# Transformer layer: normalisation, multi-head attention, shared and top-two routed experts

A Trainium2 kernel in raw Bass, and a series of changes to it. Each change is traced through the code, then its result is given.

The kernel keeps the activations in `resid`, normalises them in six groups, and projects keys, queries and values chunk by chunk with weights split into a high and a low part. It then runs 32 attention sweeps, in which TensorE issues 2,048 score groups and 1,024 value steps and the scalar engine makes one trip per group. The 55 expert units are woven between those steps: TensorE multiplies, the vector engine forms gates and products and adds outputs into `resid`, and GPSIMD scatters and gathers token rows. Each engine has its own instruction queue, and named semaphores with written-out counts order the queues against each other. Inside the vector queue, `link` makes an instruction's completion visible before the next one starts.

## The inputs

The reference program's inputs, by name, type and shape:

~~~text
L0_attn_x: float32 [1, 4096, 256]
L0_attn_Wq: float32 [256, 256]
L0_attn_Wk: float32 [256, 256]
L0_attn_Wv: float32 [256, 256]
L0_ffn_gate_w: float32 [8, 256]
L0_ffn_gate_b: float32 [8]
L0_ffn_w1: float32 [8, 256, 352]
L0_ffn_b1: float32 [8, 352]
L0_ffn_w3: float32 [8, 256, 352]
L0_ffn_b3: float32 [8, 352]
L0_ffn_w2: float32 [8, 352, 256]
L0_ffn_b2: float32 [8, 256]
L0_ffn_sw1: float32 [256, 352]
L0_ffn_sb1: float32 [352]
L0_ffn_sw3: float32 [256, 352]
L0_ffn_sb3: float32 [352]
L0_ffn_sw2: float32 [352, 256]
L0_ffn_sb2: float32 [256]
~~~

## The kernel

This version passes the check below. Parts that the changes do not touch are left out, as marked.

~~~python
import concourse.bass as bass
from concourse import mybir
from contextlib import ExitStack
T = 4096
D = 256
H = 16
HD = D // H
E = 8
NS = E + 1
F = 352
P = 128
EPS = 1e-5
NT = T // P
QC = 512
CH = 256
NCH = T // QC
TPC = QC // P
TPU = CH // P
DT = D // P
NJ = 2 * DT
NP_ = 2
SROW = 3 * HD
ROWS = SROW + NP_
SHIFT = 2 * HD
HALF = P // 2
ENERGY_SCALE = 1.0 / 16.0
BOUND_LIMIT = 40.0 * 16.0
SB = 3
NPB = 8
SETTLE = 10
QCH = 4
KB = 4
KTB = NT // KB
GS = 2 * NT
GH = 2 * GS
SWEEPS = 2 * H
VC = HD + 1
VW = 32
FT = [128, 128, 96]
VE = D + E
HEAD0_K = 8 * 16
HEAD_K = 4 * 16
HEAD_Q = 16 * 16
TOP = 2
ST = (TOP * T + E * (CH - 1)) // CH
SH = T // CH
UNITS = SH + ST
SA = 8
SZ = SA + ST
FIRST_VALUES = 12
FIRST_GROUPS = 2 * FIRST_VALUES + 3
UNIT_VALUES = 18
UNIT_GROUPS = 2 * UNIT_VALUES
TANH_AT = 39
JOINS = 5
SCATTERS = 3
LATE_LOADS = {0: 2, 1: 3, 3: 4, 6: 5, 11: 6, 16: 7}
BL = 32
NB_ = QC // BL
ROW_LOADS = 4
W13 = 2 * DT * F
W2C = 3 * D
GB = 3
GATHER_FROM = FIRST_GROUPS + SZ * UNIT_GROUPS + 24
GATHER_STEP = 3
X_LOADS = (0, 4, 8, 16, 24, NT)
WARM = 20
FIRST = NCH // 2
XRING = 4
PAIRS = NT // 2
SIDE_PAIR = 5
LATE_PAIR = 10
INNER = PAIRS - 2
LN_GROUPS = ((0, 4), (4, 8), (8, 12), (12, 16), (16, 24), (24, NT))
LN_LOAD = (0, 1, 2, 2, 3, 4)
def shared(u):
    return u < SA or SZ <= u < UNITS
def routed(u):
    return SA <= u < SZ
def width(u):
    return min(CH, BL * (SZ - u)) if routed(u) else CH
def part_of_tokens(u):
    return u if u < SA else u - ST
def unit_start(u):
    return FIRST_GROUPS + u * UNIT_GROUPS
def shared_loads(u):
    return sum(1 for v in range(u + 1) if shared(v) and v % 2 == u % 2)
def key_job(c):
    return 4 * c if c < FIRST else 4 * FIRST + DT * (c - FIRST)
def query_job(c):
    return 4 * c + DT if c < FIRST else 4 * FIRST + DT * c
# ... lines 92 to 97 left out
def late_bank(m):
    return 2 + m % 3
def score_buffer(turn, g):
    return (turn * GH + g) % SB
def prob_slot(g):
    return g % NPB
def layer_program(nc, x, wqT, wkT, wvT, gT, gate_b, w1, w3, w2, b13, b2, ident, hones, prefix, ones, steps_c, out):
# ... lines 105 to 109 left out
    ALU = mybir.AluOpType
    ACT = mybir.ActivationFunctionType
    AX = mybir.AxisListType.X
    ds = bass.ds
    ctx = ExitStack()
    with ctx:
        def sb(name, shape, dt):
            return ctx.enter_context(nc.sbuf_tensor(name, shape, dt))
        def sem(name):
            return ctx.enter_context(nc.semaphore(name))
        qk_parts = nc.dram_tensor("qk_parts", (NP_, 2 * D, T), f32, kind="Internal").ap()
        qshift_parts = nc.dram_tensor("qshift_parts", (NP_, H, T), f32, kind="Internal").ap()
        xnT_rows = nc.dram_tensor("xnT_rows", (D, T), f32, kind="Internal").ap()
        slot_x = nc.dram_tensor("slot_x", (ST * CH, D), f32, kind="Internal").ap()
        slot_y = nc.dram_tensor("slot_y", (ST * CH, D), f32, kind="Internal").ap()
# ... lines 125 to 158 left out
        with ExitStack() as fallback:
            q_every = fallback.enter_context(nc.sbuf_tensor("q_every", [P, T], f32r))
            q_tile = fallback.enter_context(nc.sbuf_tensor("q_tile", [P, P], f32r))
        with ExitStack() as front:
            first_cols = front.enter_context(nc.sbuf_tensor("first_cols", [P, 3072], f32))
            wqk_lo = front.enter_context(nc.sbuf_tensor("wqk_lo", [P, 2, DT, D], f32r))
            wqk_hi = front.enter_context(nc.sbuf_tensor("wqk_hi", [P, 2, DT, D], f32r))
            wvg_lo = front.enter_context(nc.sbuf_tensor("wvg_lo", [P, DT, VE], f32r))
            wvg_hi = front.enter_context(nc.sbuf_tensor("wvg_hi", [P, DT, VE], f32r))
# ... lines 168 to 171 left out
        with ExitStack() as stage:
            x_parts = stage.enter_context(nc.sbuf_tensor("x_parts", [P, XRING * 2 * DT * QC], f32r))
            part_a = stage.enter_context(nc.sbuf_tensor("part_a", [P, 2 * NP_ * DT * QC], f32))
            x_full = stage.enter_context(nc.sbuf_tensor("x_full", [P, 2 * DT * QC], f32))
            part_q = stage.enter_context(nc.sbuf_tensor("part_q", [P, NP_ * DT * QC], f32))
# ... lines 177 to 216 left out
        PS = ctx.enter_context(nc.psum_tensor("PS", [P, 8 * QC], f32))
        def bank(b, n=1):
            return PS[:, b * QC:(b + n) * QC]
# ... lines 220 to 335 left out
        N_CONST = 4
        N_CONST2 = 6
        def stored(c):
            return (c // 2 + 1) * (16 * NP_)
        F_BANK = 6
        O_BANK = 7
        def f_half(w):
            return PS[:, F_BANK * QC + w * CH:F_BANK * QC + (w + 1) * CH]
# ... lines 344 to 365 left out
        def _(sp):
            def load_x(i):
                lo, hi = X_LOADS[i], X_LOADS[i + 1]
                sp.dma_start(resid[:, lo:hi, :], x_v[:, lo:hi, :]).then_inc(s_x[i], 16)
            load_x(0)
            for w, src in enumerate((wqT, wkT)):
                sp.dma_start(wqk[:, w, :, :], src.rearrange("(t p) n -> p t n", p=P)).then_inc(s_const, 16)
            sp.dma_start(ident_sb[:, :], ident).then_inc(s_const, 16)
            load_x(1)
            sp.dma_start(hones_sb[:, :, :], hones).then_inc(s_const, 16)
            load_x(2)
            sp.dma_start(wvg[:, :, 0:D], wvT.rearrange("(t p) n -> p t n", p=P)).then_inc(s_const2, 16)
            sp.dma_start(wvg[:, :, D:VE], gT.rearrange("(t p) n -> p t n", p=P)).then_inc(s_const2, 16)
            load_x(3)
            load_x(4)
# ... lines 381 to 398 left out
            def store_keys(c):
                for s, ready in enumerate((s_hi, s_res)):
                    sp.wait_ge(ready, key_job(c) + DT)
                    sp.dma_start(store_v[s][:, DT:2 * DT, c * QC:(c + 1) * QC], key_part[c % 2][:, s, :, :].bitcast(f32)).then_inc(s_kst[c % 2], 16)
# ... lines 403 to 486 left out
            def next_queries(h, sweep):
                sp.wait_ge(s_scores, h * GH + (sweep + 1) * GS + sweep * SETTLE)
                load_q_rows(sp, h + 1, sweep, s_q[sweep])
                load_q_shift(sp, h + 1, sweep, s_q[sweep])
            def next_keys(h, i):
                sp.wait_ge(s_scores, h * GH + GS + 2 * KTB * (i + 1) + (SETTLE if i == KB - 1 else 0))
                load_k_rows(h + 1, i)
            def zero_rows(lo, hi):
                for i in range(lo, hi):
                    sp.wait_ge(s_scores, 10 + i)
                    sp.dma_start(slot_x[i * CH:(i + 1) * CH, :].rearrange("(p a) d -> p (a d)", p=P), zeros[:, :]).then_inc(s_zst, 16)
# ... lines 498 to 527 left out
            head_loads(H * GH)
            sp.wait_ge(s_resid, SH + SWEEPS - 2)
            for c in range(QCH):
                sp.wait_ge(s_used, (c + 1) * TPC)
                sp.dma_start(out_v[:, c * TPC:(c + 1) * TPC, :], resid[:, c * TPC:(c + 1) * TPC, :]).then_inc(s_out, 16)
            for c in range(QCH, NCH):
                sp.wait_ge(s_used, (c + 1) * TPC)
                sp.wait_ge(s_yc, SZ + 2 * (c - QCH) + 2)
                sp.dma_start(out_v[:, c * TPC:(c + 1) * TPC, 0:D - HD], resid[:, c * TPC:(c + 1) * TPC, 0:D - HD]).then_inc(s_out, 16)
            sp.wait_ge(s_resid, SH + SWEEPS)
            for c in range(QCH, NCH - 2):
                sp.dma_start(out_v[:, c * TPC:(c + 1) * TPC, D - HD:D], resid[:, c * TPC:(c + 1) * TPC, D - HD:D]).then_inc(s_out, 16)
            sp.wait_ge(s_out, 16 * (NCH + QCH))
        @block.tensor
        def _(pe):
# ... lines 543 to 556 left out
            def turn_xn(c):
# ... lines 558 to 561 left out
                if paired[0]:
                    pe.wait_ge(s_vc, min(paired[0], SIDE_PAIR))
                for dt in range(DT):
                    for t in range(TPC):
# ... lines 566 to 578 left out
                def moving(buf, dt):
                    return buf[:, dt, :] if w else buf[:, dt, :].rearrange("p (t j r) -> p j t r", t=TPC, j=QCH)
# ... lines 581 to 589 left out
            def keys(c, i):
                if c == 1 and i == 0:
                    pe.wait_ge(s_wl, 1)
                pe.wait_ge(s_res, key_job(c - 1) + i + 1)
                project(c, 1, i, 2 + i)
            def queries(c, i):
                pe.wait_ge(s_res, query_job(c - 1) + i + 1)
                project(c, 0, i, 4 + i)
# ... lines 598 to 617 left out
            def value_rows(n):
                if n == 0:
                    pe.wait_ge(s_vwl, 1)
                if n < SIDE_PAIR or n == LATE_PAIR:
                    pe.wait_ge(s_xt, DT * turned[0])
# ... lines 623 to 769 left out
            def up_both(u, j):
                if u >= UNITS:
                    return
                if j == 2 and u == 0:
                    pe.wait_ge(s_prc, 1)
                if j == 0 and u > 0:
                    pe.wait_ge(s_prod, 3 * u)
                if j == 0:
                    pe.wait_ge(s_w13, u + 1)
                    pe.wait_ge(s_xboth, u + 1)
                if j == 1 or (j == 2 and u == 0):
                    pe.wait_ge(s_prod, 3 * u + j)
                if j == 2 and u > 0:
                    pe.wait_ge(s_yc, u)
                up(u, j, 0)
                up(u, j, 1).then_inc(s_ab, 1)
            def down_tile(u, t):
                if u < 0 or t * P >= width(u):
                    return
                if t == 0:
                    if u + 1 < UNITS:
                        pe.wait_ge(s_prod, 3 * u + 5)
                    pe.wait_ge(s_w2, u + 1)
                    pe.wait_ge(s_hlo, u + 1)
                down(u, t)
            issued = [0, 0, 0]
            def next_scores(count):
                for n in range(issued[0], issued[0] + count):
                    if n < SB:
                        pe.wait_ge(s_vc, INNER)
                    if n >= SB:
                        pe.wait_ge(s_exp, n - SB + 1)
                        issued[2] = max(issued[2], n - SB + 1)
                    if n < H * GH:
                        scores(n // GH, n // GH, n % GH)
                issued[0] += count
            def next_values(count):
                for m in range(issued[1], issued[1] + count):
                    if issued[2] < 2 * m + 2:
                        pe.wait_ge(s_exp, 2 * m + 2)
                        issued[2] = 2 * m + 2
                    values(m // GS, m // NT % 2, m % NT)
                issued[1] += count
            def count_choices():
                pe.wait_ge(s_prod, 2)
# ... lines 815 to 818 left out
            def unit(u):
                next_scores(2)
                up_both(u, 0)
                next_scores(2)
                next_values(2)
                next_scores(3)
                up_both(u, 1)
                next_scores(2)
                next_values(2)
                next_scores(3)
                next_values(2)
                next_scores(3)
                next_values(2)
                next_scores(3)
                if u == 0:
                    count_choices()
                down_tile(u - 1, 0)
                down_tile(u - 1, 1)
                next_scores(3)
                next_values(2)
                next_scores(3)
                next_values(2)
                next_scores(3)
                up_both(u, 2)
                next_scores(2)
                next_values(2)
                next_scores(3)
                next_values(2)
                next_scores(3)
                next_values(2)
                next_scores(1)
            next_scores(SB)
            value_rows(INNER)
            next_scores(2)
            value_rows(INNER + 1)
            next_scores(2)
            pe.wait_ge(s_vin, 2)
            next_values(1)
            for n in range(2):
                next_scores(1)
                next_values(1)
            while issued[1] < FIRST_VALUES:
                next_scores(2)
                next_values(1)
            for u in range(UNITS):
                unit(u)
            for n in range(6):
                next_scores(2)
                next_values(1)
            down_tile(UNITS - 1, 0)
            down_tile(UNITS - 1, 1)
            while issued[1] < SWEEPS * NT:
                next_scores(2)
                next_values(1)
        @block.scalar
        def _(act):
            def root(g):
                lo, hi = LN_GROUPS[g]
                act.wait_ge(s_var, g + 1)
                nc.scalar.activation(ln_t[:, 1, lo:hi], ln_t[:, 0, lo:hi], ACT.Sqrt).then_inc(s_std, 1)
            def take_tokens(c):
                act.wait_ge(s_tr, c + 1)
                if c >= 2:
                    act.wait_ge(s_xd[c % 2], 16 * (c // 2))
                    act.wait_ge(s_xl, c - 1)
                for dt in range(DT):
                    nc.scalar.activation(xh[c % XRING][:, dt, :], bank(dt), ACT.Copy).then_inc(s_xh, 1)
                    nc.scalar.activation(xfull[:, c % 2, dt, :], bank(dt), ACT.Copy).then_inc(s_xt, 1)
# ... lines 887 to 892 left out
            def split_keys(c, i):
                if i == 0 and c >= 2:
                    act.wait_ge(s_kst[c % 2], stored(c - 2))
                if i == 0 and c:
                    act.wait_ge(s_nk, c)
                b = 2 + i
                act.wait_ge(s_qk, key_job(c) + i + 1)
                nc.scalar.activation(key_part[c % 2][:, 0, i, :], bank(b), ACT.Copy).then_inc(s_hi, 1)
                nc.scalar.activation(sq[:, 1, i, :], bank(b), ACT.Square).then_inc(s_sq, 1)
            def split_queries(c, i):
                if i == 0 and 2 <= c < 6:
                    act.wait_ge(s_qst[c % 2], stored(c - 2))
                if i == 0 and c == 6:
                    act.wait_ge(s_kst[1], stored(7))
                if i == 0 and c == 7:
                    act.wait_ge(s_kst[0], stored(6))
                if i == 0 and c:
                    act.wait_ge(s_nq, c)
                b = 4 + i if c < FIRST else late_bank((c - FIRST) * DT + i)
                act.wait_ge(s_qk, query_job(c) + i + 1)
                nc.scalar.activation(query_part[c][:, 0, i, :], bank(b), ACT.Copy).then_inc(s_hi, 1)
                nc.scalar.activation(sq[:, 0, i, :], bank(b), ACT.Square).then_inc(s_sq, 1)
            def keep_values(n):
                if n == 12:
                    act.wait_ge(s_qlate[0], 16 * NP_)
                act.wait_ge(s_v, n + 1)
                src = bank(pair_bank(n), 2).rearrange("p (i n) -> p i n", i=2)
                nc.scalar.activation(v_all[:, 2 * n:2 * n + 2, :], src[:, :, 0:VE], ACT.Copy).then_inc(s_vc, 1)
            root(0)
            take_first()
            root(1)
            act.wait_ge(s_const, 16 * N_CONST)
            nc.scalar.activation(wqk_hi[:, :, :, :], wqk, ACT.Copy).then_inc(s_wh, 1)
            split_keys(0, 0)
            split_keys(0, 1)
            take_tokens(1)
            split_queries(0, 0)
            split_queries(0, 1)
            root(2)
            act.wait_ge(s_const2, 16 * N_CONST2)
            nc.scalar.activation(wvg_hi[:, :, :], wvg, ACT.Copy).then_inc(s_vwh, 1)
            for c in range(1, FIRST):
                split_keys(c, 0)
                if c == 3:
                    root(4)
                split_keys(c, 1)
                if c > 1:
                    keep_values(2 * c - 3)
                split_queries(c, 0)
                take_tokens(c + 1)
                split_queries(c, 1)
                if c == 1:
                    root(3)
                keep_values(2 * c - 2)
            for c in range(FIRST, NCH):
                split_keys(c, 0)
                if c < NCH - 1:
                    take_tokens(c + 1)
                if c == FIRST:
                    keep_values(5)
                split_keys(c, 1)
                if c == FIRST:
                    root(5)
                    act.wait_ge(s_nq, FIRST)
                    nc.scalar.activation(qnorm[0:HALF, :], bank(6)[0:HALF, :], ACT.Sqrt).then_inc(s_qn, 1)
                keep_values(c + 2)
            split_queries(4, 0)
            split_queries(4, 1)
            split_queries(5, 0)
            split_queries(5, 1)
            act.wait_ge(s_kb, 1)
            nc.scalar.activation(kmax[:, 1:2], bank(7)[:, P:P + 1], ACT.Sqrt).then_inc(s_kroot, 1)
# ... lines 965 to 979 left out
            for h in range(H):
                for g in range(GH):
# ... lines 982 to 992 left out
                    u, place = divmod(h * GH + g - FIRST_GROUPS - TANH_AT, UNIT_GROUPS)
                    if place == 0 and 0 <= u < UNITS:
                        tanh(u)
            act.wait_ge(s_resid, SH + SWEEPS)
            for c in range(NCH - 2, NCH):
                nc.scalar.dma_start(out_v[:, c * TPC:(c + 1) * TPC, D - HD:D], resid[:, c * TPC:(c + 1) * TPC, D - HD:D]).then_inc(s_out, 16)
        @block.gpsimd
        def _(pool):
            nc.gpsimd.memset(hones_b[:, :, :], 0.0).then_inc(s_hb, 1)
            pool.wait_ge(s_xn, NCH - 1)
            nc.gpsimd.memset(v_head[:, :, :], 0.0).then_inc(s_ones, 1)
            pool.wait_ge(s_ones, 1)
            for r in range(2):
                nc.gpsimd.memset(k_stack[r * HALF + SHIFT:r * HALF + SHIFT + NP_, :].bitcast(f32), 1.0).then_inc(s_kone, 1)
                pool.wait_ge(s_kone, r + 1)
            nc.gpsimd.memset(v_head[:, :, HD:HD + 1], 1.0).then_inc(s_ones, 1)
            pool.wait_ge(s_ones, 2)
            for half in range(2):
                pool.wait_ge(s_qst[half], stored(FIRST - 2 + half))
            load_q_rows(nc.gpsimd, 0, 0, s_qfirst)
            store_shift(nc.gpsimd, 0)
            pool.wait_ge(s_sst[0], 16 * NP_)
            load_q_shift(nc.gpsimd, 0, 0, s_qfirst)
            pool.wait_ge(s_qlate[1], 16 * NP_)
            nc.gpsimd.memset(w2_raw[FT[2]:P, 2, :], 0.0).then_inc(s_wz, 1)
            pool.wait_ge(s_wz, 1)
            nc.gpsimd.memset(zeros[:, :], 0.0).then_inc(s_zero, 1)
            pool.wait_ge(s_zero, 1)
            def load_shared(u):
                if u >= 2:
                    pool.wait_ge(s_xboth, u - 1)
                nc.gpsimd.dma_start(slot_in[:, u % 2, :].rearrange("p (t n) -> p t n", t=DT),
                                    xnT_rows[:, part_of_tokens(u) * CH:(part_of_tokens(u) + 1) * CH].rearrange("(t p) n -> p t n", p=P)).then_inc(s_xin[u % 2], 16)
            def row_load(u):
                if u >= 2:
                    pool.wait_ge(s_scat[u % 2], 16 * TPU * TOP * (u // 2))
                rows = y_sb[:, u % 2, :].rearrange("p (t d) -> p t d", t=TPU)
                nc.gpsimd.dma_start(rows, x[0, u * CH:(u + 1) * CH, :].rearrange("(t p) d -> p t d", p=P)).then_inc(s_xs[u % 2], 16)
            def scatter(u):
                pool.wait_ge(s_scores, unit_start(1 + u // SCATTERS) + 4 + 10 * (u % SCATTERS))
                rows = y_sb[:, u % 2, :].rearrange("p (t d) -> p t d", t=TPU)
                pool.wait_ge(s_xs[u % 2], 16 * (u // 2 + 1))
                for t in range(TPU):
                    tile = u * TPU + t
                    last = nc.gpsimd.tensor_scalar(rows[:, t, :], rows[:, t, :], mv[:, tile, 0:1], rstd[:, tile:tile + 1],
                                                   ALU.subtract, ALU.mult)
                last.then_inc(s_xrow, 1)
                pool.wait_ge(s_xrow, u + 1)
                for t in range(TPU):
                    for k in range(TOP):
# ... lines 1043 to 1047 left out
            def store_y(u):
                pool.wait_ge(s_yc, u + 1)
                nc.gpsimd.dma_start(slot_y[(u - SA) * CH:(u - SA + 1) * CH, :].rearrange("(t p) d -> p t d", p=P),
                                    y_sb[:, u % 2, :].rearrange("p (t d) -> p t d", t=TPU)).then_inc(s_yst[u % 2], 16)
            for half in range(2):
                pool.wait_ge(s_xd[half], 16 * FIRST)
            load_shared(0)
            load_shared(1)
            for u in range(SZ + 1):
                if u + 2 < SA or u + 2 in (SZ, SZ + 1):
                    load_shared(u + 2)
                if u == 0:
                    pool.wait_ge(s_pos, 1)
                    row_load(0)
                    pool.wait_ge(s_zst, 16 * ST)
                for v in range(SCATTERS * u, min(SCATTERS * (u + 1), SH)):
                    scatter(v)
                if routed(u - 1):
                    store_y(u - 1)
            pool.wait_ge(s_yst[0], 16 * ((ST + 1) // 2))
            pool.wait_ge(s_yst[1], 16 * (ST // 2))
            for c in range(NT):
                b = c % GB
                if c in LATE_LOADS:
                    load_shared(SZ + LATE_LOADS[c])
                if c >= GB:
                    pool.wait_ge(s_used, c - GB + 1)
                for k in range(TOP):
                    pool.wait_ge(s_scores, GATHER_FROM + GATHER_STEP * (TOP * c + k))
                    nc.gpsimd.indirect_dma_start(
                        out=got[b][:, k, :], out_offset=None, in_=slot_y,
                        in_offset=bass.IndirectOffsetOnAxis(ap=pos[:, c, k:k + 1], axis=0)).then_inc(s_got[b], 16)
        @block.vector
        def _(dve):
            steps = [0]
            def link(ins):
                steps[0] += 1
                ins.then_inc(s_dve, 1)
                dve.wait_ge(s_dve, steps[0])
            V = nc.vector
            V.memset(o_t[:, :, :], 0.0).then_inc(s_warm, 1)
            def variances(g):
                lo, hi = LN_GROUPS[g]
                dve.wait_ge(s_x[LN_LOAD[g]], 16)
                for t in range(lo, hi):
                    last = V.bn_stats(stats[:, t, :], resid[:, t, :])
                link(last)
                for t in range(lo, hi):
                    last = V.bn_aggr(mv[:, t, :], stats[:, t, :])
                link(last)
                V.tensor_scalar(ln_t[:, 0, lo:hi], mv[:, lo:hi, 1], EPS, None, ALU.add).then_inc(s_var, 1)
            def deviations(g):
                lo, hi = LN_GROUPS[g]
                dve.wait_ge(s_var, g + 1)
                dve.wait_ge(s_std, g + 1)
                link(V.reciprocal(rstd[:, lo:hi], ln_t[:, 1, lo:hi]))
                link(V.tensor_tensor(ln_t[:, 2, lo:hi], rstd[:, lo:hi], rstd[:, lo:hi], ALU.mult))
                link(V.tensor_tensor(ln_t[:, 2, lo:hi], ln_t[:, 2, lo:hi], ln_t[:, 0, lo:hi], ALU.mult))
                link(V.tensor_scalar(ln_t[:, 2, lo:hi], ln_t[:, 2, lo:hi], -0.5, 1.5, ALU.mult, ALU.add))
                link(V.tensor_tensor(rstd[:, lo:hi], rstd[:, lo:hi], ln_t[:, 2, lo:hi], ALU.mult))
            def normalise(c):
                if c >= 2:
                    dve.wait_ge(s_tr, c - 1)
                for t in range(TPC):
                    tile = c * TPC + t
                    last = V.tensor_scalar(xn[:, c % 2, t, :], resid[:, tile, :], mv[:, tile, 0:1], rstd[:, tile:tile + 1],
                                           ALU.subtract, ALU.mult)
                    if c == 0:
                        last.then_inc(s_first, 1)
                if c:
                    last.then_inc(s_xn, 1)
            def tokens_low(c):
                for dt in range(DT):
                    dve.wait_ge(s_xt, DT * c + dt + 1)
                    dve.wait_ge(s_xh, DT * c + dt + 1)
                    last = V.tensor_tensor(xl[c % XRING][:, dt, :], xfull[:, c % 2, dt, :], xh[c % XRING][:, dt, :].bitcast(f32), ALU.subtract)
                last.then_inc(s_xl, 1)
            def key_rest(c, i):
                dve.wait_ge(s_sq, key_job(c) + i + 1)
                buf = key_part[c % 2]
                V.tensor_tensor(buf[:, 1, i, :], bank(2 + i), buf[:, 0, i, :].bitcast(f32), ALU.subtract).then_inc(s_res, 1)
            def query_rest(c, i):
                dve.wait_ge(s_sq, query_job(c) + i + 1)
                buf = query_part[c]
                b = 4 + i if c < FIRST else late_bank((c - FIRST) * DT + i)
                V.tensor_tensor(buf[:, 1, i, :], bank(b), buf[:, 0, i, :].bitcast(f32), ALU.subtract).then_inc(s_res, 1)
            variances(0)
            deviations(0)
            normalise(0)
            dve.wait_ge(s_const, 16 * N_CONST)
            dve.wait_ge(s_hb, 1)
            V.tensor_copy(hones_b[:, :, P - H:P], hones_sb[:, :, :]).then_inc(s_hb, 1)
            variances(1)
            deviations(1)
            normalise(1)
            key_rest(0, 0)
            dve.wait_ge(s_wh, 1)
            V.tensor_tensor(wqk_lo[:, :, :, :], wqk, wqk_hi[:, :, :, :].bitcast(f32), ALU.subtract).then_inc(s_wl, 1)
            tokens_low(0)
            key_rest(0, 1)
            tokens_low(1)
            query_rest(0, 0)
            query_rest(0, 1)
            variances(2)
            deviations(2)
            normalise(2)
            dve.wait_ge(s_vwh, 1)
            V.tensor_tensor(wvg_lo[:, :, :], wvg, wvg_hi[:, :, :].bitcast(f32), ALU.subtract).then_inc(s_vwl, 1)
            for c in range(1, FIRST):
                key_rest(c, 0)
                if c == 3:
                    deviations(4)
                    normalise(4)
                key_rest(c, 1)
                if c == 1:
                    variances(3)
                query_rest(c, 0)
                tokens_low(c + 1)
                query_rest(c, 1)
                if c == 1:
                    deviations(3)
                    normalise(3)
                if c == 2:
                    variances(4)
                if c == 3:
                    normalise(5)
                    variances(5)
            for c in range(FIRST, NCH):
                key_rest(c, 0)
                if c < NCH - 1:
                    tokens_low(c + 1)
                key_rest(c, 1)
                if c == FIRST:
                    deviations(5)
                if c < NCH - 2:
                    normalise(c + 2)
            dve.wait_ge(s_nk, NCH)
            V.reduce_max(kmax[:, 0:1], bank(7), axis=AX).then_inc(s_mk, 1)
            query_rest(4, 0)
            dve.wait_ge(s_kt, 1)
            link(V.reduce_max(krow[0:1, P:P + H], bank(7)[0:1, 0:P].rearrange("p (c h) -> p h c", h=H), axis=AX))
            V.tensor_copy(krow[0:1, 0:P].rearrange("p (c h) -> p c h", h=H),
                          krow[0:1, P:P + H].unsqueeze(1).to_broadcast([1, NCH, H])).then_inc(s_krow, 1)
# ... lines 1191 to 1195 left out
            def shift_rows(half):
# ... lines 1197 to 1200 left out
                V.scalar_tensor_tensor(spart[rows, 1, :], qnorm[rows, :], kmax[rows, 2:3], spart[rows, 0, :].bitcast(f32),
                                       ALU.mult, ALU.subtract).then_inc(s_s1, 1)
            shift_rows(0)
            query_rest(6, 0)
# ... lines 1205 to 1218 left out
            with dve.If(flag):
# ... lines 1220 to 1240 left out
                for n in range(NCH):
# ... lines 1242 to 1244 left out
                    dve.wait_ge(s_gc, n + 1)
                    V.tensor_tensor(spart[0:H, 1, :], PS[0:H, n * QC:(n + 1) * QC], spart[0:H, 0, :].bitcast(f32), ALU.subtract).then_inc(s_shift, 1)
            def copy_v(h, i):
                tiles = slice(i * KTB, (i + 1) * KTB)
                V.tensor_copy(v_head[:, tiles, 0:HD], v_all[:, tiles, ds(h * HD, HD)]).then_inc(s_vh, 1)
            dve.wait_ge(s_ones, 2)
            def keep_inner(n):
                dve.wait_ge(s_v, n + 1)
                src = bank(pair_bank(n), 2).rearrange("p (i n) -> p i n", i=2)
                V.tensor_copy(v_all[:, 2 * n:2 * n + 2, :], src[:, :, 0:VE]).then_inc(s_vin, 1)
# ... lines 1255 to 1263 left out
            def bc(ap):
                return ap.unsqueeze(2).to_broadcast([P, NT, E])
            def over_tokens(ap):
                return ap.unsqueeze(1).to_broadcast([P, NT, E])
# ... lines 1268 to 1274 left out
            link(V.reduce_max(rs[:, 0, :], lg, axis=AX))
            V.tensor_tensor(bi, lg, bc(rs[:, 0, :]), ALU.subtract).then_inc(s_lg_m, 1)
            dve.wait_ge(s_lg_e, 1)
            link(V.reduce_sum(rs[:, 0, :], sc, axis=AX))
# ... lines 1279 to 1284 left out
                link(V.tensor_tensor(t1, t1, down, ALU.mult))
                link(V.reduce_max(rs[:, 1, :], t1, axis=AX))
                link(V.tensor_tensor(oh, down, bc(rs[:, 1, :]), ALU.is_equal))
                if k == 0:
                    link(V.scalar_tensor_tensor(bi, oh, -3.0e38, bi, ALU.mult, ALU.add))
            V.tensor_tensor(chosen[:, :, :], oh1, oh2, ALU.add).then_inc(s_mask, 1)
            for k, oh in enumerate((oh1, oh2)):
                link(V.tensor_tensor(t1, sc, oh, ALU.mult))
                link(V.reduce_sum(weight[:, :, k], t1, axis=AX))
            def places():
                cnt, full, end, over, start, key, rank, rest, jump = (sizes[:, i, :] for i in range(9))
                for e in range(E):
                    last = V.tensor_tensor_scan(cum[:, :, e], ones_sb[:, 0:NT], ranks[:, 1, :, e], 0.0, ALU.mult, ALU.add)
                link(last)
                link(V.tensor_copy(cnt, cum[:, NT - 1, :]))
                def tiles_above(lo, dst):
                    link(V.tensor_scalar(over, cnt, -float(lo), None, ALU.add))
                    link(V.tensor_tensor(cmp_sz[:, :, :], over.unsqueeze(2).to_broadcast([P, E, E]),
                                         steps_sb[:, E:2 * E].unsqueeze(1).to_broadcast([P, E, E]), ALU.is_gt))
                    link(V.reduce_sum(dst, cmp_sz[:, :, :], axis=AX))
                tiles_above(CH - 0.5, full)
                tiles_above(E * CH + CH - 0.5, end)
                link(V.tensor_tensor(full, full, end, ALU.add))
                link(V.tensor_tensor_scan(end, ones_sb[:, 0:E], full, 0.0, ALU.mult, ALU.add))
                link(V.tensor_tensor(start, end, full, ALU.subtract))
                link(V.tensor_scalar(rest, full, float(CH), None, ALU.mult))
                link(V.tensor_tensor(key, cnt, rest, ALU.subtract))
                link(V.scalar_tensor_tensor(key, key, 2.0 * E, steps_sb[:, 0:E], ALU.mult, ALU.add))
                link(V.tensor_tensor(cmp_sz[:, :, :], key.unsqueeze(1).to_broadcast([P, E, E]),
                                     key.unsqueeze(2).to_broadcast([P, E, E]), ALU.is_gt))
                link(V.reduce_sum(rank, cmp_sz[:, :, :], axis=AX))
                link(V.tensor_scalar(rank, rank, end[:, E - 1:E], None, ALU.add))
                link(V.tensor_tensor(jump, rank, end, ALU.subtract))
                link(V.tensor_scalar(jump, jump, float(CH), None, ALU.mult))
                link(V.tensor_scalar(start, start, float(CH), None, ALU.mult))
                link(V.tensor_tensor(at, cum, ranks[:, 1, :, :], ALU.subtract))
                link(V.tensor_tensor(at, at, ranks[:, 0, :, :], ALU.add))
                link(V.tensor_tensor(t1, at, over_tokens(rest), ALU.is_ge))
                link(V.tensor_tensor(t1, t1, over_tokens(jump), ALU.mult))
                link(V.tensor_tensor(at, at, over_tokens(start), ALU.add))
                link(V.tensor_tensor(at, at, t1, ALU.add))
                for k, oh in enumerate((oh1, oh2)):
                    link(V.tensor_tensor(t1, at, oh, ALU.mult))
                    link(V.reduce_sum(posf[:, :, k], t1, axis=AX))
                V.tensor_copy(pos[:, :, :], posf[:, :, :]).then_inc(s_pos, 1)
                tiles = steps_sb[0:1, 2 * E:2 * E + ST].unsqueeze(2).to_broadcast([1, ST, E])
                link(V.tensor_tensor(tile_c[:, :, :], tiles, end[0:1, :].unsqueeze(1).to_broadcast([1, ST, E]), ALU.is_ge))
                link(V.reduce_sum(tile_f[:, :], tile_c[:, :, :], axis=AX))
                link(V.scalar_tensor_tensor(tile_f[:, :], tile_c[:, :, E - 1], -float(E), tile_f[:, :], ALU.mult, ALU.add))
                link(V.tensor_tensor(tile_c[:, :, :], tiles, rank[0:1, :].unsqueeze(1).to_broadcast([1, ST, E]), ALU.is_equal))
                link(V.tensor_tensor(tile_c[:, :, :], tile_c[:, :, :],
                                     steps_sb[0:1, 2 * E:3 * E].unsqueeze(1).to_broadcast([1, ST, E]), ALU.mult))
                link(V.reduce_sum(tile_r[:, :], tile_c[:, :, :], axis=AX))
                link(V.scalar_tensor_tensor(tile_f[:, :], tile_r[:, :], 1.0, tile_f[:, :], ALU.add, ALU.add))
                V.tensor_copy(tile_slot[:, :], tile_f[:, :]).then_inc(s_pos, 1)
            changed = [0]
            def resid_written(ins):
                changed[0] += 1
                ins.then_inc(s_resid, 1)
            def take_output(n):
                dve.wait_ge(s_pv, n + 1)
                V.transpose(o_t[:, :, :].rearrange("p b d -> p (b d)"), bank(O_BANK)).then_inc(s_osb, 1)
            def add_output(n):
# ... lines 1348 to 1356 left out
                resid_written(V.tensor_tensor(dst, dst, o_n[:, :, :], ALU.add))
                assert n != SWEEPS - 2 or changed[0] == SH + SWEEPS - 2
            def next_v(h, i):
                if i < KB - 1:
# ... lines 1361 to 1364 left out
            def gate(u, j):
                if j == 0:
                    dve.wait_ge(s_b[u % 2], (u // 2) * 16 + 16)
                dve.wait_ge(s_ab, 3 * u + j + 1)
                V.tensor_scalar(gate_in[0:FT[j], 0:width(u)], f_half(0)[0:FT[j], 0:width(u)], bias_sb[0:FT[j], u % 2, j:j + 1], 0.5,
                                ALU.add, ALU.mult).then_inc(s_gin, 1)
            def product(u, j):
                dve.wait_ge(s_gin, 3 * u + j + 1)
                V.scalar_tensor_tensor(prod[u % 2][0:FT[j], j, 0:width(u)], f_half(1)[0:FT[j], 0:width(u)], bias_sb[0:FT[j], u % 2, 3 + j:4 + j],
                                       gate_in[0:FT[j], 0:width(u)], ALU.add, ALU.mult).then_inc(s_prod, 1)
            def hidden(u):
                dve.wait_ge(s_tanh, u + 1)
                V.scalar_tensor_tensor(hid[:, :, 0:width(u)], hid[:, :, 0:width(u)], 1.0, prod[u % 2][:, :, 0:width(u)], ALU.add, ALU.mult).then_inc(s_hid, 1)
# ... lines 1378 to 1382 left out
            def hidden_lo(u):
# ... lines 1384 to 1386 left out
                V.tensor_tensor(hid_lo[0:FT[2], 2, own], hid[0:FT[2], 2, own], hid_hi[0:FT[2], 2, own].bitcast(f32),
                                ALU.subtract).then_inc(s_hlo, 1)
            def up_hi(u):
                dve.wait_ge(s_w13r, 32 * (u + 1))
                V.tensor_copy(w13_hi[u % 2][:, :, :, :], w13_raw[:, :, :, :]).then_inc(s_w13h, 1)
            def up_lo(u):
                dve.wait_ge(s_w13h, u + 1)
                V.tensor_tensor(w13_lo[u % 2][:, :, :, :], w13_raw[:, :, :, :], w13_hi[u % 2][:, :, :, :].bitcast(f32), ALU.subtract).then_inc(s_w13, 1)
            def down_hi(u):
                dve.wait_ge(s_w2r, 48 * (u + 1))
                V.tensor_copy(w2_hi[:, :, :], w2_raw[:, :, :]).then_inc(s_w2h, 1)
            def down_lo(u):
                dve.wait_ge(s_w2h, u + 1)
                V.tensor_tensor(w2_lo[:, :, :], w2_raw[:, :, :], w2_hi[:, :, :].bitcast(f32), ALU.subtract).then_inc(s_w2, 1)
            def turn_tokens(u):
                dve.wait_ge(s_slots[u % 2], 16 * ROW_LOADS * ((u - SA) // 2 + 1))
                V.transpose(x_t[:, :], slot_in[:, u % 2, :]).then_inc(s_tt, 1)
            def tokens_hi(u):
                if shared(u):
                    dve.wait_ge(s_xin[u % 2], 16 * shared_loads(u))
                else:
                    dve.wait_ge(s_tt, u - SA + 1)
                dve.wait_ge(s_ab, 3 * u)
                V.tensor_copy(x_hi[:, :], slot_in[:, u % 2, :] if shared(u) else x_t[:, :]).then_inc(s_xhi, 1)
            def tokens_lo(u):
                dve.wait_ge(s_xhi, u + 1)
                V.tensor_tensor(x_lo[:, :], slot_in[:, u % 2, :] if shared(u) else x_t[:, :], x_hi[:, :].bitcast(f32),
                                ALU.subtract).then_inc(s_xboth, 1)
            def keep(u):
                dve.wait_ge(s_y, u + 1)
# ... lines 1417 to 1428 left out
            def combine():
# ... lines 1430 to 1438 left out
                dve.wait_ge(s_used, c + 1)
            def after_values(m):
                n, kt = (m - 1) // NT, (m - 1) % NT + 1
                if kt == 2 and n:
                    if n % 2 == 0:
                        next_v(n // 2 - 1, KB - 1)
                    add_output(n - 1)
                if kt == NT:
                    take_output(n)
                elif n % 2 == 1 and n < SWEEPS - 1 and kt % KTB == 0:
                    next_v(n // 2, kt // KTB - 1)
            def join(u, count):
                for n in range(count if u >= SZ + 2 else 0):
                    if joined[0] < NT:
                        combine()
# ... lines 1454 to 1462 left out
            for u in range(UNITS + 1):
# ... lines 1464 to 1468 left out
                if u:
                    hidden(u - 1)
                after_values(m + 2)
                if u:
                    hidden_hi(u - 1)
                    hidden_lo(u - 1)
                if real:
                    gate(u, 1)
                    product(u, 1)
                after_values(m + 4)
                if more:
                    up_hi(u + 1)
                after_values(m + 6)
                if more:
                    up_lo(u + 1)
                after_values(m + 8)
                join(u, 2)
                if u == 0:
                    dve.wait_ge(s_pre, 1)
                    V.tensor_copy(ranks[:, :, :, :].rearrange("p a t e -> p (a t e)"), bank(F_BANK)).then_inc(s_prc, 1)
                    dve.wait_ge(s_prc, 1)
                else:
                    keep(u - 1)
                after_values(m + 10)
                if real:
                    down_hi(u)
                    down_lo(u)
                after_values(m + 12)
                join(u, 1)
                if routed(u + 1):
                    turn_tokens(u + 1)
                if real:
                    gate(u, 2)
                    product(u, 2)
                after_values(m + 14)
                if more:
                    tokens_hi(u + 1)
                    tokens_lo(u + 1)
                if u == 0:
                    places()
                after_values(m + 16)
                join(u, JOINS - 3)
                after_values(m + 18)
            while joined[0] < NT:
                combine()
            for m in range(FIRST_VALUES + (UNITS + 1) * UNIT_VALUES + 2, SWEEPS * NT + 2, 2):
                after_values(m)
            add_output(SWEEPS - 1)
def kernel(**inputs):
    import numpy as np
# ... lines 1519 to 1527 left out
    def slots(shared, routed):
        return np.concatenate([shared[None], routed], 0)
# ... lines 1530 to 1544 left out
    aps = [nc.dram_tensor("in_" + n, v.shape, mb.dt.from_np(v.dtype), kind="ExternalInput").ap() for n, v in arrays.items()]
    out = nc.dram_tensor("out_0", (1, T, D), mb.dt.float32, kind="ExternalOutput").ap()
# ... lines 1547 to 1550 left out
~~~

## The check

Each version is built for the chip and then run in the instruction-level simulator with its race detector on. The run must end, and the outputs must be finite and agree with the reference within bounds. A version can fail by a data race (a PSUM bank conflict among them), a semaphore race, a deadlock, NaN or inf, wrong values, a read of memory that it has not written, or a refusal by the build. The simulator fills memory that was never written with NaN and refuses most reads of bytes that still belong to an earlier tile.

## Change 1, to the kernel above

~~~diff
--- before.py
+++ after.py
@@ -839,9 +839,9 @@
                 next_scores(3)
                 next_values(2)
                 next_scores(3)
+                next_values(2)
+                next_scores(2)
                 up_both(u, 2)
-                next_scores(2)
-                next_values(2)
                 next_scores(3)
                 next_values(2)
                 next_scores(3)
@@ -865,8 +865,11 @@
             for n in range(6):
                 next_scores(2)
                 next_values(1)
+            next_scores(3)
             down_tile(UNITS - 1, 0)
             down_tile(UNITS - 1, 1)
+            next_scores(1)
+            next_values(1)
             while issued[1] < SWEEPS * NT:
                 next_scores(2)
                 next_values(1)
@@ -1291,7 +1294,7 @@
             for k, oh in enumerate((oh1, oh2)):
                 link(V.tensor_tensor(t1, sc, oh, ALU.mult))
                 link(V.reduce_sum(weight[:, :, k], t1, axis=AX))
-            def places():
+            def counts():
                 cnt, full, end, over, start, key, rank, rest, jump = (sizes[:, i, :] for i in range(9))
                 for e in range(E):
                     last = V.tensor_tensor_scan(cum[:, :, e], ones_sb[:, 0:NT], ranks[:, 1, :, e], 0.0, ALU.mult, ALU.add)
@@ -1317,6 +1320,8 @@
                 link(V.tensor_tensor(jump, rank, end, ALU.subtract))
                 link(V.tensor_scalar(jump, jump, float(CH), None, ALU.mult))
                 link(V.tensor_scalar(start, start, float(CH), None, ALU.mult))
+            def places():
+                start, rest, jump = (sizes[:, i, :] for i in (4, 7, 8))
                 link(V.tensor_tensor(at, cum, ranks[:, 1, :, :], ALU.subtract))
                 link(V.tensor_tensor(at, at, ranks[:, 0, :, :], ALU.add))
                 link(V.tensor_tensor(t1, at, over_tokens(rest), ALU.is_ge))
@@ -1327,6 +1332,8 @@
                     link(V.tensor_tensor(t1, at, oh, ALU.mult))
                     link(V.reduce_sum(posf[:, :, k], t1, axis=AX))
                 V.tensor_copy(pos[:, :, :], posf[:, :, :]).then_inc(s_pos, 1)
+            def experts_of_tiles():
+                end, rank = (sizes[:, i, :] for i in (2, 6))
                 tiles = steps_sb[0:1, 2 * E:2 * E + ST].unsqueeze(2).to_broadcast([1, ST, E])
                 link(V.tensor_tensor(tile_c[:, :, :], tiles, end[0:1, :].unsqueeze(1).to_broadcast([1, ST, E]), ALU.is_ge))
                 link(V.reduce_sum(tile_f[:, :], tile_c[:, :, :], axis=AX))
@@ -1493,19 +1500,23 @@
                 if real:
                     down_hi(u)
                     down_lo(u)
+                if u == 0:
+                    counts()
                 after_values(m + 12)
                 join(u, 1)
                 if routed(u + 1):
                     turn_tokens(u + 1)
+                after_values(m + 14)
                 if real:
                     gate(u, 2)
                     product(u, 2)
-                after_values(m + 14)
                 if more:
                     tokens_hi(u + 1)
                     tokens_lo(u + 1)
                 if u == 0:
                     places()
+                if u == 1:
+                    experts_of_tiles()
                 after_values(m + 16)
                 join(u, JOINS - 3)
                 after_values(m + 18)
~~~

The change moves two score and value batches ahead of `up_both(u, 2)` and `after_values(m + 14)` ahead of `gate(u, 2)`, splits `places`, and issues extra scores around the last `down_tile` calls. Two things are to be checked: whether `experts_of_tiles` fills `tile_slot` before any load reads it, and whether every `s_exp` count awaited in `next_scores` is one that the scalar engine reaches.

`experts_of_tiles` runs in vector round `u == 1`, one round after `counts` left `end` and `rank` in `sizes`, and ends by writing `tile_slot`. Units below `SA` = 8 are shared, so unit 8 is the first to need an expert. Its weights pass through the single `w13_raw`, which `up_lo(7)` still reads in round 6. That place holds.

TensorE issues 27 scores before the units and 36 in each of 55, which makes 2,007. The six short trips make 2,019, with 1,008 values. The added 3 and 1 make 2,023, with 1,009 values. Fifteen closing trips remain, and the fifteenth starts at n = 2,051, where `next_scores` awaits `s_exp` at `n - SB + 1` = 2,049.

The scalar loop makes `H * GH` = 2,048 trips, one group each, so the count stops at 2,048. The last `next_values(1)` is never issued, so `s_pv` lacks its 32nd increment. `take_output(31)` waits for it and `add_output(31)` stands behind. `s_resid` ends one short of `SH + SWEEPS` = 48, which the sync and scalar queues await.

Verdict: it deadlocks.

Result: the version deadlocked.

~~~text
DeadlockException: Deadlock detected!
simulate(): machine quiescent with 8 timeline(s) still parked — deadlock:
  The program has branches, so an instruction said to be still to come may never run.
  Core 0: PE is stuck at I-18141 (EventSemaphore, just before kernel.py:746): s_exp (Sem165) is 2048 and must be >= 2049. Everything found on this core that adds to it has run; ACT I-22638 (Activation, kernel.py:994) is the last in program order.
  Core 0: DVE is stuck at I-26735 (StreamTranspose, kernel.py:1353): s_pv (Sem167) is 31 and must be >= 32. PE I-18145 (Matmult, kernel.py:746) would add 1, but comes 4 instructions after I-18141, where PE is stuck.
[cut]
~~~

## Change 2, to the kernel above

This one passes the check and is taken as given; a later change starts from it.

~~~diff
--- before.py
+++ after.py
@@ -933,16 +933,14 @@
             nc.scalar.activation(wvg_hi[:, :, :], wvg, ACT.Copy).then_inc(s_vwh, 1)
             for c in range(1, FIRST):
                 split_keys(c, 0)
-                if c == 3:
-                    root(4)
                 split_keys(c, 1)
                 if c > 1:
                     keep_values(2 * c - 3)
                 split_queries(c, 0)
                 take_tokens(c + 1)
                 split_queries(c, 1)
-                if c == 1:
-                    root(3)
+                if c < FIRST:
+                    root(c + 2)
                 keep_values(2 * c - 2)
             for c in range(FIRST, NCH):
                 split_keys(c, 0)
@@ -952,7 +950,6 @@
                     keep_values(5)
                 split_keys(c, 1)
                 if c == FIRST:
-                    root(5)
                     act.wait_ge(s_nq, FIRST)
                     nc.scalar.activation(qnorm[0:HALF, :], bank(6)[0:HALF, :], ACT.Sqrt).then_inc(s_qn, 1)
                 keep_values(c + 2)
@@ -999,6 +996,10 @@
         @block.gpsimd
         def _(pool):
             nc.gpsimd.memset(hones_b[:, :, :], 0.0).then_inc(s_hb, 1)
+            pool.wait_ge(s_wh, 1)
+            nc.gpsimd.tensor_tensor(wqk_lo[:, :, :, :], wqk, wqk_hi[:, :, :, :].bitcast(f32), ALU.subtract).then_inc(s_wl, 1)
+            pool.wait_ge(s_vwh, 1)
+            nc.gpsimd.tensor_tensor(wvg_lo[:, :, :], wvg, wvg_hi[:, :, :].bitcast(f32), ALU.subtract).then_inc(s_vwl, 1)
             pool.wait_ge(s_xn, NCH - 1)
             nc.gpsimd.memset(v_head[:, :, :], 0.0).then_inc(s_ones, 1)
             pool.wait_ge(s_ones, 1)
@@ -1141,26 +1142,25 @@
             deviations(1)
             normalise(1)
             key_rest(0, 0)
-            dve.wait_ge(s_wh, 1)
-            V.tensor_tensor(wqk_lo[:, :, :, :], wqk, wqk_hi[:, :, :, :].bitcast(f32), ALU.subtract).then_inc(s_wl, 1)
             tokens_low(0)
             key_rest(0, 1)
             tokens_low(1)
             query_rest(0, 0)
+            variances(2)
             query_rest(0, 1)
-            variances(2)
             deviations(2)
             normalise(2)
-            dve.wait_ge(s_vwh, 1)
-            V.tensor_tensor(wvg_lo[:, :, :], wvg, wvg_hi[:, :, :].bitcast(f32), ALU.subtract).then_inc(s_vwl, 1)
             for c in range(1, FIRST):
                 key_rest(c, 0)
-                if c == 3:
-                    deviations(4)
-                    normalise(4)
                 key_rest(c, 1)
                 if c == 1:
                     variances(3)
+                if c == 2:
+                    variances(4)
+                if c == 3:
+                    normalise(5)
+                if c == 1:
+                    dve.wait_ge(s_vwl, 1)
                 query_rest(c, 0)
                 tokens_low(c + 1)
                 query_rest(c, 1)
@@ -1168,17 +1168,16 @@
                     deviations(3)
                     normalise(3)
                 if c == 2:
-                    variances(4)
+                    deviations(4)
+                    normalise(4)
+                    variances(5)
                 if c == 3:
-                    normalise(5)
-                    variances(5)
+                    deviations(5)
             for c in range(FIRST, NCH):
                 key_rest(c, 0)
                 if c < NCH - 1:
                     tokens_low(c + 1)
                 key_rest(c, 1)
-                if c == FIRST:
-                    deviations(5)
                 if c < NCH - 2:
                     normalise(c + 2)
             dve.wait_ge(s_nk, NCH)
~~~

## Change 3, to the kernel above

~~~diff
--- before.py
+++ after.py
@@ -839,9 +839,9 @@
                 next_scores(3)
                 next_values(2)
                 next_scores(3)
+                next_values(2)
+                next_scores(2)
                 up_both(u, 2)
-                next_scores(2)
-                next_values(2)
                 next_scores(3)
                 next_values(2)
                 next_scores(3)
@@ -865,10 +865,13 @@
             for n in range(6):
                 next_scores(2)
                 next_values(1)
+            next_scores(3)
             down_tile(UNITS - 1, 0)
             down_tile(UNITS - 1, 1)
+            next_scores(1)
+            next_values(1)
             while issued[1] < SWEEPS * NT:
-                next_scores(2)
+                next_scores(min(2, SWEEPS * GS + SB - issued[0]))
                 next_values(1)
         @block.scalar
         def _(act):
@@ -1291,7 +1294,7 @@
             for k, oh in enumerate((oh1, oh2)):
                 link(V.tensor_tensor(t1, sc, oh, ALU.mult))
                 link(V.reduce_sum(weight[:, :, k], t1, axis=AX))
-            def places():
+            def counts():
                 cnt, full, end, over, start, key, rank, rest, jump = (sizes[:, i, :] for i in range(9))
                 for e in range(E):
                     last = V.tensor_tensor_scan(cum[:, :, e], ones_sb[:, 0:NT], ranks[:, 1, :, e], 0.0, ALU.mult, ALU.add)
@@ -1317,6 +1320,8 @@
                 link(V.tensor_tensor(jump, rank, end, ALU.subtract))
                 link(V.tensor_scalar(jump, jump, float(CH), None, ALU.mult))
                 link(V.tensor_scalar(start, start, float(CH), None, ALU.mult))
+            def places():
+                start, rest, jump = (sizes[:, i, :] for i in (4, 7, 8))
                 link(V.tensor_tensor(at, cum, ranks[:, 1, :, :], ALU.subtract))
                 link(V.tensor_tensor(at, at, ranks[:, 0, :, :], ALU.add))
                 link(V.tensor_tensor(t1, at, over_tokens(rest), ALU.is_ge))
@@ -1327,6 +1332,8 @@
                     link(V.tensor_tensor(t1, at, oh, ALU.mult))
                     link(V.reduce_sum(posf[:, :, k], t1, axis=AX))
                 V.tensor_copy(pos[:, :, :], posf[:, :, :]).then_inc(s_pos, 1)
+            def experts_of_tiles():
+                end, rank = (sizes[:, i, :] for i in (2, 6))
                 tiles = steps_sb[0:1, 2 * E:2 * E + ST].unsqueeze(2).to_broadcast([1, ST, E])
                 link(V.tensor_tensor(tile_c[:, :, :], tiles, end[0:1, :].unsqueeze(1).to_broadcast([1, ST, E]), ALU.is_ge))
                 link(V.reduce_sum(tile_f[:, :], tile_c[:, :, :], axis=AX))
@@ -1493,19 +1500,23 @@
                 if real:
                     down_hi(u)
                     down_lo(u)
+                if u == 0:
+                    counts()
                 after_values(m + 12)
                 join(u, 1)
                 if routed(u + 1):
                     turn_tokens(u + 1)
+                after_values(m + 14)
                 if real:
                     gate(u, 2)
                     product(u, 2)
-                after_values(m + 14)
                 if more:
                     tokens_hi(u + 1)
                     tokens_lo(u + 1)
                 if u == 0:
                     places()
+                if u == 1:
+                    experts_of_tiles()
                 after_values(m + 16)
                 join(u, JOINS - 3)
                 after_values(m + 18)
~~~

The change reorders work around `up_both(u, 2)` and `gate(u, 2)`, splits `places` into three functions, and issues extra scores near the last `down_tile` calls with a cap in the closing loop. Two things are to be checked: whether `next_scores` awaits only `s_exp` counts that are reached, and whether the values that `after_values(m + 14)` awaits are issued without needing `product(u, 2)`.

TensorE issues 27 scores before the units and 36 in each of 55, which makes 2,007. The six short trips make 2,019 scores and 1,008 values, and the calls around `down_tile` make 2,023 and 1,009. Fifteen closing trips follow. `SWEEPS * GS + SB` is 2,051, so fourteen trips add two scores and the fifteenth adds `min(2, 0)` = 0. The largest n is 2,050, which awaits `n - SB + 1` = 2,048. The scalar loop makes `H * GH` = 2,048 trips, so that count is reached.

In `unit(u)` seven calls of `next_values(2)` now precede `up_both(u, 2)`. These are the 14 values that `after_values(m + 14)` can wait for. They need the first 52 + 36u groups, while `tanh(u)` comes after group index 66 + 36u, so `tanh(u)`, which awaits `product(u, 2)`, is not in their way. A sweep ending at m + 12 or before is taken by an earlier `after_values`. `up_both(u, 2)` then raises `s_ab` for `gate(u, 2)`. `counts` precedes `places`, and `experts_of_tiles` reads `end` and `rank` one round later.

Verdict: it passes the check.

Result: the version passed the check.

## Change 4, on top of change 3

~~~diff
--- before.py
+++ after.py
@@ -865,13 +865,12 @@
             for n in range(6):
                 next_scores(2)
                 next_values(1)
-            next_scores(3)
+            next_scores(2)
             down_tile(UNITS - 1, 0)
             down_tile(UNITS - 1, 1)
-            next_scores(1)
             next_values(1)
             while issued[1] < SWEEPS * NT:
-                next_scores(min(2, SWEEPS * GS + SB - issued[0]))
+                next_scores(2)
                 next_values(1)
         @block.scalar
         def _(act):
~~~

The change issues two scores instead of three before the last `down_tile` calls, drops the single score after them, and removes the cap from the closing loop. Two things are to be checked: whether enough scores precede `down_tile(UNITS - 1, 0)` for `s_hlo` to reach its count, and whether the last `next_scores` call awaits an `s_exp` count no greater than `H * GH`.

`down_tile(54, 0)` awaits `s_hlo` at 55, which `hidden_lo(54)` raises after `hidden(54)` has waited for `s_tanh` at 55. The scalar loop calls `tanh(54)` in the trip of group index 27 + 39 + 54 * 36 = 2,010. Before this `down_tile`, TensorE issues 27 + 55 * 36 = 2,007 scores, 12 in the six short trips, and 2 more, which makes 2,021. The last of them, n = 2,020, awaits `s_exp` at 2,018. The Trainium skill's page "PSUM — Partial Sum Buffer" states that ScalarE's queue is strict FIFO, so `tanh(54)` is already past by then. Vector round 54 asks for values up to 12 + 55 * 18 = 1,002, and `after_values(m + 2)` in round 55 for 1,004. As 1,008 are issued, round 55 reaches `hidden(54)` and then `hidden_lo(54)`.

After `down_tile`, one value makes 1,009, which leaves fifteen closing trips. Two scores in each bring 2,021 to 2,051, so the largest n is 2,050. It awaits 2,050 - 3 + 1 = 2,048, equal to `H * GH` and to the scalar loop's trips. The last value, m = 1,023, needs 2,048 as well, which `issued[2]` already holds.

Verdict: it passes the check.

Result: the version passed the check.

## Change 5, on top of change 2

~~~diff
--- before.py
+++ after.py
@@ -1178,6 +1178,8 @@
                 if c < NCH - 1:
                     tokens_low(c + 1)
                 key_rest(c, 1)
+                if c == FIRST:
+                    deviations(5)
                 if c < NCH - 2:
                     normalise(c + 2)
             dve.wait_ge(s_nk, NCH)
~~~

The change adds a call of `deviations(5)` after `key_rest(c, 1)` when `c == FIRST`, beside the call that already ends the preceding loop. Two things are to be checked: whether the added call's waits on `s_var` and `s_std` are met by the existing increments, and whether `ln_t` still holds group 5's values while no other engine reads the `rstd` columns being rewritten.

In the version it starts from, the vector engine calls `variances` once for each of the six groups, the last at the end of `c == 2`, so `s_var` reaches 6. The scalar engine calls `root(0)` to `root(2)` and then `root(c + 2)` for c = 1 to 3, so `s_std` reaches 6. `deviations(5)` awaits 6 on both. The call at `c == 3` has already waited for these counts, so the added call passes the same waits.

Group 5 covers columns 24 to 31. `variances(5)` wrote `ln_t[:, 0, 24:32]` and `root(5)` wrote `ln_t[:, 1, 24:32]`; `deviations` writes only `ln_t[:, 2, lo:hi]` and `rstd`. The added call thus recomputes the same values, each step closed by `link`. `normalise(6)` and `normalise(7)`, which read these `rstd` columns, come after it on the vector queue. On GPSIMD, `scatter` reads `rstd` behind `pool.wait_ge(s_pos, 1)`, and the vector engine raises `s_pos` in `places`, later on its in-order queue. No read on another engine overlaps the rewrite.

Verdict: it passes the check.

Result: the version passed the check.
